# A change to a kernel

A Trainium2 kernel in raw Bass. Each change is traced through the code before it is run; then its result is given, and at the end why.

## The inputs

The reference program's inputs, by name, type and shape:

~~~text
x: float32 [16, 256, 128]
ctx_1024: float32 [16, 64, 128]
fside_BxSxS2_0: float32 [16, 256, 64]
mask_BxS2_ik0: int32 [16, 64]
mask_1x1xSxS2_ik0: int32 [1, 1, 256, 64]
mask_SxS2_bk1: bool [256, 64]
mask_BxS2_bf0: bool [16, 64]
g_xattn: float32 [4]
g_ffn: float32 [4]
L0_xattn_Wq_w: float32 [128, 128]
L0_xattn_Wq_b: float32 [128]
L0_xattn_Wk_w: float32 [128, 128]
L0_xattn_Wk_b: float32 [128]
L0_xattn_Wv_w: float32 [128, 128]
L0_xattn_Wv_b: float32 [128]
L0_xattn_Wo_w: float32 [128, 128]
L0_xattn_Wo_b: float32 [128]
L0_ffn_gate_w: float32 [8, 128]
L0_ffn_W1: float32 [8, 128, 512]
L0_ffn_b1: float32 [8, 512]
L0_ffn_W2: float32 [8, 512, 128]
L0_ffn_b2: float32 [8, 128]
L0_ffn_sW1: float32 [128, 512]
L0_ffn_sb1: float32 [512]
L0_ffn_sW2: float32 [512, 128]
L0_ffn_sb2: float32 [128]
L1_xattn_w_q: float32 [128, 128]
L1_xattn_b_q: float32 [128]
L1_xattn_w_k: float32 [128, 128]
L1_xattn_b_k: float32 [128]
L1_xattn_w_v: float32 [128, 128]
L1_xattn_b_v: float32 [128]
L1_xattn_w_o: float32 [128, 128]
L1_xattn_b_o: float32 [128]
L1_ffn_weight: float32 [128, 128]
L2_xattn_Wq: float32 [128, 128]
L2_xattn_bq: float32 [128]
L2_xattn_Wk: float32 [128, 128]
L2_xattn_bk: float32 [128]
L2_xattn_Wv: float32 [128, 128]
L2_xattn_bv: float32 [128]
L2_xattn_Wo: float32 [128, 128]
L2_xattn_bo: float32 [128]
L2_ffn_w_gate: float32 [128, 16]
L2_ffn_w_noise: float32 [128, 16]
L2_ffn_W1: float32 [16, 128, 256]
L2_ffn_b1: float32 [16, 256]
L2_ffn_W2: float32 [16, 256, 128]
L2_ffn_b2: float32 [16, 128]
L3_xattn_Wq: float32 [128, 128]
L3_xattn_bq: float32 [128]
L3_xattn_Wk: float32 [128, 128]
L3_xattn_bk: float32 [128]
L3_xattn_Wv: float32 [128, 128]
L3_xattn_bv: float32 [128]
L3_xattn_Wo: float32 [128, 128]
L3_xattn_bo: float32 [128]
L3_ffn_switch_w: float32 [128, 8]
L3_ffn_switch_b: float32 [8]
L3_ffn_w1: float32 [8, 128, 512]
L3_ffn_b1: float32 [8, 512]
L3_ffn_w2: float32 [8, 512, 128]
L3_ffn_b2: float32 [8, 128]
~~~

## The kernel

This version passes the check below. Parts that the changes do not touch are left out, as marked.

~~~python
from contextlib import ExitStack
import numpy as np
import concourse.bass as bass
from concourse import mybir
ALU = mybir.AluOpType
ACT = mybir.ActivationFunctionType
AXX = mybir.AxisListType.X
AXXY = mybir.AxisListType.XY
F32 = mybir.dt.float32
I32 = mybir.dt.int32
U32 = mybir.dt.uint32
U8 = mybir.dt.uint8
P = 128
B, S, SK, D = 16, 256, 64, 128
NH, DK = 16, 8
NT = B * S // P
CH = 4
NC = NT // CH
CT = CH * P
QT = S // P
GH = 4
NG = NH // GH
NP = NH // 2
LAYERS = 4
E0, F0 = 8, 512
CHOICES = (2, 1)
HT = NT // 2
HALF = tuple(c * HT + E0 - 1 for c in CHOICES)
GROUPS = tuple(2 * -(-tiles // CH) for tiles in HALF)
ROWS = max(GROUPS) // 2 * CT
# ... lines 31 to 40 left out
NV = 2 * DK + 2
VW = B * NP * NV
NS = 6
RT3 = 5 * HT * E0 + 2 * (HT // 2 + HT) * E0
# ... lines 45 to 48 left out
        self.sem, self.base = sem, base
# ... lines 50 to 68 left out
def build(nc, ins, out, sorted_x, sorted_y, sorted_z, token_y):
    ctx = ExitStack()
    with ctx:
# ... lines 72 to 75 left out
        def sem(name):
            return ctx.enter_context(nc.semaphore(name))
# ... lines 78 to 122 left out
        xrows = sb("xrows", [P, NT, D])
# ... lines 124 to 145 left out
        pen1, pkp = (xrows[:, k * NT // 4:(k + 1) * NT // 4, :].rearrange("p t d -> p (t d)").rearrange("p (b k) -> p b k", b=B) for k in range(2))
        fetched = xrows
# ... lines 148 to 158 left out
        rows = sb("rows", [P, NT * 2], I32)
# ... lines 160 to 170 left out
        fourT = xrows[:].rearrange("p t d -> p (t d)").rearrange("p (s k n) -> p s k n", s=2, k=4)
# ... lines 172 to 174 left out
        rows_high = xrows[:].rearrange("p t d -> p (t d)")[:, 0:(NC - LOW) * CH * ZW].rearrange("p (t d) -> p t d", d=ZW)
# ... lines 176 to 178 left out
        rt3 = [ctxz[:, h * RT3:h * RT3 + 5 * HT * E0].rearrange("p (k t e) -> p k t e", k=5, e=E0) for h in range(2)]
        upto3 = [ctxz[:, h * RT3 + 5 * HT * E0:(h + 1) * RT3].rearrange("p (k t e) -> p k t e", k=2, e=E0) for h in range(2)]
        ended3 = [ctxz[0:1, h * RT3 + 5 * HT * E0:h * RT3 + 5 * HT * E0 + HALF[1] * E0].rearrange("p (n e) -> p n e", e=E0) for h in range(2)]
        on = vraw[:].rearrange("p s d -> p (s d)")
        onT = attnT[:].rearrange("p s d -> p (s d)")
        rc = sb("rc", [P, NH, 2])
        lna = sb("lna", [P, 2, CH, 2])
        lnd = sb("lnd", [P, 2, CH])
        lnr = sb("lnr", [P, 2, CH])
        lnb = sb("lnb", [P, 2, CH])
        lna0 = sb("lna0", [P, NC // 2, CH, 2])
        lnd0, lnr0, lnb0, lnh0 = (sb(name, [P, NC // 2, CH]) for name in ("lnd0", "lnr0", "lnb0", "lnh0"))
        lnh = sb("lnh", [P, 2, CH])
        bvs = rden[:].rearrange("p s k -> p (s k)")
        psS = pb("psS", (P, NG, 512))
        psT = pb("psT")
        psM = pb("psM")
        psO = pb("psO", (P, 2, 512))
        psV, psB, psY = psO[:, 0, :], psO[:, 1, :], psM[:]
        moe_out = [psO, psS[:, 2:4, :]]
        ld = {n: sem("ld_" + n) for n in "x0 x1 first att0 ctx const attw mask ffn0 ffn1 ffn2 ffn3 gate zero blank".split()}
        def stages(prefix, steps, n):
            sems = {k: sem(f"{prefix}_{k}") for k in steps}
            return [{k: Count(sems[k], per_stage * before) for k, per_stage in steps.items()} for before in range(n)]
        ln = stages("ln", LN_STEPS, len(LN_PLACE))
        LN = {n: Stage(**ln[k]) for n, k in LN_PLACE.items()}
        AT = [Stage(**stages("att", ATT_STEPS, 1)[0])]
        FF = [Stage(**stages(f"ffn{n}", dict.fromkeys(names.split(), 0), 1)[0])
              for n, names in enumerate((FFN_NAMES, "", "", FFN_NAMES))]
        s_stat = sem("stats")
        s_rn = sem("rstd_steps")
        s_setup = sem("setup")
        s_pen = sem("penalties")
        s_tg = sem("tanh_gates")
        s_vz = sem("vblk_preset")
        s_bv = sem("value_bias_spread")
        s_add, s_max, s_shift = sem("biased"), sem("row_max"), sem("shifted")
        s_t, s_pT, s_pv = sem("probs_turned"), sem("probs_turned_kept"), sem("values_weighted")
        s_oT, s_oN, s_rc, s_on = sem("sums_kept"), sem("outputs_turned"), sem("sums_inverted"), sem("outputs_scaled")
        s_ont, s_onT, s_y, s_res = sem("heads_turned"), sem("heads_kept"), sem("projected"), sem("attention_added")
        s_qp, s_qT, s_s, s_kv = sem("queries"), sem("queries_kept"), sem("scores"), sem("keys_values_kept")
        s_first, s_part, s_bn1, s_bnq, s_bnf = sem("first_inverse_stds"), sem("half_chunks_combined"), sem("stats_after_experts"), sem("stats_for_queries"), sem("stats_for_ffn")
        s_lnp, s_xn = sem("norm_steps"), sem("normed")
        s_xq, s_xf = sem("normed_for_queries_kept"), sem("normed_for_ffn_kept")
        s_rstd = sem("inverse_stds")
        s_b0, s_bs = sem("first_bias_added"), sem("shared_bias_added")
        s_bx, s_b2 = sem("attention_bias_added"), sem("expert_bias_added")
        s_full, s_free = sem("shared_bank_filled"), sem("shared_bank_read")
        s_up, s_relu = sem("four_up"), sem("four_relu")
        s_one = sem("value_ones_preset")
        s_four = sem("four_setup")
        s_rt = [sem("route0")]
        s_lg = [sem("logits0")]
        s_gates = [sem("gates0"), sem("gates3")]
        s_half = [sem("route3_half0"), sem("route3_half1")]
        s_rank = [sem("ranks0")]
        s_cnt = [sem("one_hots0")]
        s_sc, s_xl, s_st, s_ga = ([[sem(f"{name}{r}_{s}") for s in range(2)] for r in range(2)]
                                  for name in ("scatter", "sorted_load", "sorted_store", "fetch"))
        s_dev, s_nr, s_nt, s_nk = sem("ffn0_deviations"), sem("ffn0_normed"), sem("ffn0_turned"), sem("ffn0_kept")
        s_token, s_ids = sem("tokens_set"), [sem(f"sorted_tokens_loaded{h}") for h in range(2)]
        s_ys, s_yl = [sem(f"outputs_scattered{k}") for k in range(YS)], [sem(f"outputs_loaded{k}") for k in range(NC // 2)]
        s_tw = sem("ternary_steps")
        s_ws = sem("ternary_sum")
        s_out = sem("out")
        block = ctx.enter_context(nc.Block())
        def tile_of(b, qt):
            return b * QT + qt
        def group_size(r, g):
            n = GROUPS[r] // 2
            return HALF[r] - (n - 1) * CH if g % n == n - 1 else CH
        def first_tile(r, g):
            n = GROUPS[r] // 2
            return g // n * HALF[r] + g % n * CH
        SINGLE = GROUPS[1] - 2
        def outputs_before(g):
            return min(g, SINGLE) + sum(group_size(1, k) for k in range(SINGLE, g))
        def moe_sync(sp_):
            q, n = FF[0], GROUPS[0] // 2
            def load(h, g, s, first):
                if not first:
                    sp_.wait_ge(*q.xgt(h * n + g - 1))
                sp_.dma_start(xg[:, s].rearrange("p (t d) -> p t d", t=CH), sorted_x[h][bass.ds(g * CT, CT), :].rearrange("(t p) d -> p t d", p=P)).then_inc(s_xl[0][s], 16)
            def store(h, g, s, size=CH):
                sp_.wait_ge(*q.ye(h * n + g + 1))
                sp_.dma_start(sorted_y[h][bass.ds(g * CT, size * P), :].rearrange("(t p) d -> p t d", p=P), yb[:, s, 0:size * P].rearrange("p (t d) -> p t d", t=size)).then_inc(s_st[0][s], 16)
            for h in range(2):
                sp_.wait_ge(s_sc[0][h], CHOICES[0] * HT * 16)
                for s in range(2):
                    load(h, s, s, h == 0)
                if h:
                    for s in range(2):
                        store(0, n - 2 + s, s, group_size(0, n - 2 + s))
                with sp_.Fori(1, n // 2) as i:
                    for s in range(2):
                        load(h, i * 2 + s, s, False)
                        store(h, i * 2 + s - 2, s)
            for s in range(2):
                store(1, n - 2 + s, s, group_size(0, n - 2 + s))
        def scattered(slot, g):
            return 16 * sum(group_size(1, k) for k in range(slot, g, YS))
        def last_moe_sync(sp_):
            q, n = FF[3], GROUPS[1] // 2
            def load(g):
                if g > 1:
                    sp_.wait_ge(*q.xgt(g - 1))
                sp_.dma_start(xg[:, g % 2].rearrange("p (t d) -> p t d", t=CH),
                              sorted_z[g // n][g % n * CT:(g % n + 1) * CT, 0:D].rearrange("(t p) d -> p t d", p=P)).then_inc(s_xl[1][g % 2], 16)
            def tokens_of(h):
                sp_.dma_start(ids[:, h, :], sorted_z[h][0:HALF[1] * P, D:D + 1].bitcast(I32).rearrange("(t p) o -> p (t o)", p=P), allow_slow_non_contiguous=True).then_inc(s_ids[h], 16)
            def outputs_of(h):
                for k in range(YS):
                    sp_.wait_ge(s_ys[k], scattered(k, (h + 1) * n))
                for cc in range(NC // 2):
                    sp_.dma_start(fetched[:, h * HT + cc * CH:h * HT + (cc + 1) * CH, :],
                                  token_y[h][cc * CT:(cc + 1) * CT, :].rearrange("(t p) d -> p t d", p=P)).then_inc(s_yl[cc], 16)
            for h in range(2):
                sp_.wait_ge(s_sc[1][h], HT * 16)
                load(h * n)
                load(h * n + 1)
                tokens_of(h)
                for g in range(2, n):
                    load(h * n + g)
                    if h and g == 3:
                        outputs_of(0)
            outputs_of(1)
        @block.sync
        def _(sp_):
            sp_.dma_start(ident[:], ins["ident"]).then_inc(ld["first"], 16)
            for h in range(2):
                sp_.dma_start(x[:, h * HT:(h + 1) * HT, :], ins["x"][h * HT * P:(h + 1) * HT * P].rearrange("(t p) d -> p t d", p=P)).then_inc(ld[f"x{h}"], 16)
            sp_.dma_start(wat[:, 0], ins["wat"][0].rearrange("w i o -> i w o")).then_inc(ld["att0"], 16)
            sp_.dma_start(hmask[:], ins["hmask"]).then_inc(ld["first"], 16)
            sp_.dma_start(bqk[:], ins["bqk"]).then_inc(ld["att0"], 16)
            sp_.wait_ge(s_setup, 2)
            for h in range(2):
                sp_.dma_start(bvh[64 * h:64 * h + 64, h * D // 2:(h + 1) * D // 2],
                              ins["bv"][h].partition_broadcast(P // 2)).then_inc(ld["att0"], 16)
            sp_.dma_start(bo0[:], ins["bo"][0].partition_broadcast(P)).then_inc(ld["att0"], 16)
            sp_.dma_start(bo[:], ins["bo"].partition_broadcast(1)).then_inc(ld["att0"], 16)
# ... lines 319 to 349 left out
            with sp_.Fori(0, ROWS // CT) as g:
                for h in range(2):
                    sp_.dma_start(sorted_x[h][bass.ds(g * CT, CT), :].rearrange("(t p) d -> p t d", p=P), zeros.rearrange("p (t d) -> p t d", t=CH)).then_inc(ld["zero"], 16)
# ... lines 353 to 365 left out
        def statistics(n, tile, count):
            for t in range(count):
                nc.vector.bn_stats(st[:, bass.ds(tile + t, 1), :], x[:, bass.ds(tile + t, 1), :]).then_inc(s_bn1 if n == 2 else s_stat, 1)
        def ln_vector(dve, n):
            q = LN[n]
            if n == 0:
                for h in range(2):
                    dve.wait_ge(ld[f"x{h}"], 16)
                    statistics(0, h * HT, HT)
# ... lines 375 to 396 left out
            for c in range(NC):
                for t in range(c * CH, c * CH + CH - 1):
                    op = nc.vector.tensor_scalar(xrows[:, t, :], x[:, t, :], mean[:, t:t + 1], y[:, t:t + 1], ALU.subtract, ALU.mult)
                op.then_inc(q.xn.sem, 1)
        def first_norm_scalar(act, evac_queries):
            q = LN[0]
            def normalise(c):
                t = c * CH + CH - 1
                nc.scalar.activation(xrows[:, t, :], x[:, t, :], ACT.Identity, bias=vr[:, 2, t:t + 1], scale=vr[:, 1, t:t + 1]).then_inc(q.xa.sem, 1)
# ... lines 406 to 421 left out
        def first_norm_tensor(pe, queries, scores):
            q = LN[0]
            def chunk(c):
# ... lines 425 to 428 left out
                for t in range(CH):
                    mm = nc.tensor.transpose(psO[:, c % 2, t * P:(t + 1) * P], xrows[:, c * CH + t, :], ident[:])
# ... lines 431 to 457 left out
        def normalise_chunk(act, c):
            act.wait_ge(s_dev, c + 1)
            for t in range(CH):
                op = nc.scalar.activation(xrows[:, c * CH + t, :], x[:, c * CH + t, :], ACT.Identity, bias=lnb[:, c % 2, t:t + 1], scale=lnr[:, c % 2, t:t + 1])
            op.then_inc(s_nr, 1)
        def turn_chunk(pe, c):
# ... lines 464 to 466 left out
            for t in range(CH):
                mm = nc.tensor.transpose(psT[:, t * P:(t + 1) * P], xrows[:, c * CH + t, :], ident[:])
# ... lines 469 to 479 left out
        def att_tensor(pe, l):
            q = AT[l]
            def queries(b):
                nc.tensor.matmul(psM[:, 0:S], wat[:, l, 0, :], xnT[:, bass.ds(b * S, S)], start=True, stop=True).then_inc(q.qp.sem, 1)
            def keys_values(b, s):
                nc.tensor.matmul(psM[:, S:S + SK], wat[:, l, 1, :], ctxz[:, bass.ds(b * 2 * SK + SK, SK)], start=True, stop=True)
                for h in range(2):
                    at = S + SK + h * D // 2
                    mm = nc.tensor.matmul(psM[:, at:at + D // 2], ctxz[:, b * 2 * SK + (1 - h) * SK:b * 2 * SK + (3 - h) * SK],
                                          wat[:, l, 2, h * D // 2:(h + 1) * D // 2], start=True, stop=True)
                mm.then_inc(q.kv.sem, 1)
            def keep_clock(bank, count):
                for _ in range(count):
# ... lines 493 to 618 left out
        def att_vector(dve, l):
# ... lines 620 to 634 left out
            def sum_rows(u, j, early):
# ... lines 636 to 639 left out
                rows = sp[:, j, :].rearrange("p (e k a) -> p k e a", e=2, a=NP)
                nc.vector.tensor_reduce(rd, rows, AXXY, ALU.add).then_inc(q.esum.sem, 1)
                dve.wait_ge(*q.esum(u + 1))
                nc.vector.reciprocal(rd, rd).then_inc(q.erec.sem, 1)
            def residual(u, qt, k):
# ... lines 645 to 647 left out
                xt = x[:, bass.ds(u, 1), :].rearrange("p a d -> p (a d)")
# ... lines 649 to 733 left out
        def route_vector(dve, added):
# ... lines 735 to 743 left out
            choices = [oh1, oh2][:CHOICES[r]]
# ... lines 745 to 761 left out
            h, g = HT // 2, E0 // 2
# ... lines 763 to 768 left out
            for d in (1, 2, 4, 8):
                step(nc.vector.tensor_tensor(upto[:, 1 - src, :, h:], upto[:, src, :, h:], upto[:, src, :, h - d:h + HT - d], ALU.add))
                src = 1 - src
            total = upto[:, src, :, h + HT - 1, :]
            many = tmp.rearrange("p t e -> p (t e)").rearrange("p (h e k) -> p h e k", h=2, e=E0)
            step(nc.vector.tensor_tensor(many, total.rearrange("p h e -> p h e ()").broadcast_to([P, 2, E0, HT]),
                                         first_row[:, 0:HT].rearrange("p (a c k) -> p a c k", a=1, c=1).broadcast_to([P, 2, E0, HT]), ALU.is_gt))
# ... lines 776 to 781 left out
            step(nc.vector.tensor_tensor(cnt4, ps[:, 0], upto[:, src, :, h - 1:h + HT - 1], ALU.add))
            for half in range(2):
                step(nc.vector.scalar_tensor_tensor(cnt4[:, half], tsum[:, st_, half, g - 1:g + E0 - 1].rearrange("p e -> p () e").broadcast_to([P, HT, E0]),
                                                    float(P), cnt4[:, half], ALU.mult, ALU.add))
            for k, oh in enumerate(choices):
                step(nc.vector.tensor_tensor(tmp, cnt, oh, ALU.mult))
                step(nc.vector.tensor_reduce(idx, tmp, AXX, ALU.add))
                step(nc.vector.tensor_copy(rows[:, 0:NT * CHOICES[r]].rearrange("p (t c) -> p t c", c=CHOICES[r])[:, :, k], idx))
# ... lines 790 to 827 left out
        def route_parts(dve, h):
# ... lines 829 to 834 left out
            m, sm, idx = (rs[:, k, h * HT:(h + 1) * HT] for k in range(3))
            upto, ended, ts = upto3[h], ended3[h], tsum[:, :, h]
            hh, g, src = HT // 2, E0 // 2, 0
            ps = psB[:, 0:2 * HT * E0].rearrange("p (w t e) -> p w t e", w=2, e=E0)
            def over(v):
                return v.rearrange("p (t e) -> p t e", e=1).broadcast_to([P, HT, E0])
            iota = iota8[:, :].rearrange("p (t e) -> p t e", t=1).broadcast_to([P, HT, E0])
# ... lines 842 to 849 left out
            def rank():
# ... lines 851 to 855 left out
                for d in (1, 2, 4, 8):
                    step(nc.vector.tensor_tensor(upto[:, 1 - src, hh:], upto[:, src, hh:], upto[:, src, hh - d:hh + HT - d], ALU.add))
                    src = 1 - src
                nc.vector.tensor_tensor(cnt, ps[:, 0], upto[:, src, hh - 1:hh + HT - 1], ALU.add).then_inc(s_free, 1)
                many = tmp.rearrange("p t e -> p (t e)").rearrange("p (e k) -> p e k", e=E0)
                step(nc.vector.tensor_tensor(many, upto[:, src, hh + HT - 1, :].rearrange("p e -> p e ()").broadcast_to([P, E0, HT]),
                                             first_row[:, 0:HT].rearrange("p k -> p () k").broadcast_to([P, E0, HT]), ALU.is_gt))
                step(nc.vector.tensor_reduce(ts[:, 0, g:], many, AXX, ALU.add))
            def place_rows():
# ... lines 865 to 869 left out
                step(nc.vector.scalar_tensor_tensor(cnt, ts[:, st_, g - 1:g + E0 - 1].rearrange("p e -> p () e").broadcast_to([P, HT, E0]),
# ... lines 871 to 873 left out
                step(nc.vector.tensor_copy(rows[:, h * HT:(h + 1) * HT], idx))
# ... lines 875 to 883 left out
            def gates():
# ... lines 885 to 887 left out
                step(nc.vector.tensor_scalar(pw[:, 0, h * HT:(h + 1) * HT], sm, tg[:, LAYERS + 3:LAYERS + 4], None, ALU.mult))
# ... lines 889 to 950 left out
        def moe_tensor(pe, r, norm_of_last=None, logits_of_last=None, ranks_of_second=None):
            q, nf = FF[3 * r], F0 // P
            def transpose_group(g):
                pe.wait_ge(s_xl[r][g % 2], (g // 2 + 1) * 16)
# ... lines 955 to 974 left out
                mm.then_inc(q.y.sem, 1)
            if r == 0:
                pe.wait_ge(s_rt[r], ROWS_AT[r])
                pe.wait_ge(*q.x(NC))
            transpose_group(0)
            last = None
            for g in range(GROUPS[r]):
                pe.wait_ge(*q.xgT(g + 1))
                for t in range(group_size(r, g)):
                    j = first_tile(r, g) + t
                    up(j, g % 2, t)
                    if last:
                        down(*last)
                    last = (j, g % 2, t)
                    if t == 0 and g > 1 and not (r and g >= SINGLE):
                        pe.wait_ge(*q.ye(g - 1))
                    if t == 1 and g + 1 < GROUPS[r]:
                        transpose_group(g + 1)
                    if r and j == 0:
                        norm_of_last(pe)
                    if r and j == 1:
                        logits_of_last(pe)
                    if r and j == RANK_TILE:
                        ranks_of_second(pe)
            down(*last)
        def moe_scalar(act, r, keep_last=None):
            q, nf = FF[3 * r], F0 // P
            func = ACT.Gelu if r == 0 else ACT.Gelu_apprx_tanh
            def evac_group(g):
                act.wait_ge(*q.xgt(g + 1))
                if g > 1:
                    act.wait_ge(*q.up(first_tile(r, g - 1)))
                nc.scalar.activation(xgT[:, g % 2, 0:group_size(r, g) * P], psT[:, 0:group_size(r, g) * P], ACT.Copy).then_inc(q.xgT.sem, 1)
            def gelu(j):
                act.wait_ge(*q.up(j + 1))
                if j > 1:
                    act.wait_ge(*q.y(j - 1))
                for f in range(nf):
                    op = nc.scalar.activation(hs[:, j % 2, f, :], psS[:, j % 2, f * P:(f + 1) * P], func, bias=b1copy[:, j % 4, f:f + 1])
                op.then_inc(q.act.sem, 1)
            evac_group(0)
            for g in range(GROUPS[r]):
                for t in range(group_size(r, g)):
                    gelu(first_tile(r, g) + t)
                    if r and g == t == 0:
                        keep_last(act)
                    if t == 1 and g + 1 < GROUPS[r]:
                        evac_group(g + 1)
        def combine(dve, r, h, cc):
            q, nch = FF[3 * r], CHOICES[r]
            c = h * (NC // 2) + cc
            dve.wait_ge(s_ga[r][cc % 2], (h * (NC // 4) + cc // 2 + 1) * nch * CH * 16)
            for n in range(nch):
                if n:
                    dve.wait_ge(*q.ix(c + 1))
                for t in range(CH):
                    xt = x[:, bass.ds(c * CH + t, 1), :].rearrange("p a d -> p (a d)")
                    y = fetched[:, (cc * CH + t) * nch + n, :] if nch == 2 else fetched[:, c * CH + t, :]
                    op = nc.vector.scalar_tensor_tensor(xt, y, pw[:, n, bass.ds(c * CH + t, 1)], xt, ALU.mult, ALU.add)
                op.then_inc(q.x.sem if n == nch - 1 else q.ix.sem, 1)
            if r == 0:
                dve.wait_ge(*q.x(NC + c + 1))
                statistics(2, c * CH, CH)
        def combine_last(dve, h, cc):
            dve.wait_ge(s_yl[cc], (h + 1) * 16)
            for t in range(h * HT + cc * CH, h * HT + (cc + 1) * CH):
                op = nc.vector.scalar_tensor_tensor(x[:, t, :], fetched[:, t, :], pw[:, 0, t:t + 1], x[:, t, :], ALU.mult, ALU.add)
            op.then_inc(FF[3].x.sem, 1)
        def moe_vector(dve, r, take_last=None, choose_second=None, rank_second=None, place_second=None, second_gates=None):
            l, nch = 3 * r, CHOICES[r]
            q = FF[l]
            def copy_weights(j):
                g = next(k for k in range(GROUPS[r]) if j < first_tile(r, k) + group_size(r, k))
                s, t = g % 2, j - first_tile(r, g)
                e = dve.value_load(expert[0:1, bass.ds(j, 1)], min_val=0, max_val=E0 - 1)
                if j > 3:
                    dve.wait_ge(*q.y(j - 3))
                if t == 0 and g > 1:
                    dve.wait_ge(*q.ye(outputs_before(g - 1) if r else g - 1))
                nc.vector.tensor_copy(wcopy[:, j % 4, 0].rearrange("p f n -> p (f n)"), w1[:, bass.ds(e, 1), :].rearrange("p a n -> p (a n)"))
                nc.vector.tensor_copy(b1copy[:, j % 4, :], b1[:, r, bass.ds(e, 1), :].rearrange("p a n -> p (a n)"))
                nc.vector.tensor_copy(b2copy[:, s, t, :], b2[:, bass.ds(e, 1), :].rearrange("p a n -> p (a n)"))
                nc.vector.tensor_copy(wcopy[:, j % 4, 1], w2[:, bass.ds(e, 1), :, :].rearrange("p a f n -> p (a f) n")).then_inc(q.copied.sem, 1)
            def output_of_one(g, t):
                n = group_size(1, g)
                dve.wait_ge(*q.y(first_tile(1, g) + t + 1))
                if t == 0:
                    dve.wait_ge(*q.copied(first_tile(1, g) + n))
                    dve.wait_ge(s_ys[g % YS], scattered(g % YS, g))
                nc.vector.tensor_tensor(yslots[g % YS][:, t * P:(t + 1) * P], moe_out[1][:, (first_tile(1, g) + t) % 2, t * P:(t + 1) * P], b2copy[:, g % 2, t, :], ALU.add).then_inc(q.ye.sem, 1)
            def outputs(g):
                s, n = g % 2, group_size(r, g)
                dve.wait_ge(*q.y(first_tile(r, g) + n))
                dve.wait_ge(*q.copied(first_tile(r, g) + n))
                if r:
                    if g >= YS:
                        dve.wait_ge(s_ys[g % YS], scattered(g % YS, g))
                    nc.vector.tensor_tensor(yslots[g % YS][:, 0:n * P], moe_out[r][:, s, 0:n * P], b2copy[:, s, 0:n].rearrange("p t d -> p (t d)"), ALU.add).then_inc(q.ye.sem, 1)
                    return
                if g > 1:
                    dve.wait_ge(s_st[r][s], g // 2 * 16)
                nc.vector.tensor_tensor(yb[:, s, 0:n * P], moe_out[r][:, s, 0:n * P], b2copy[:, s, 0:n].rearrange("p t d -> p (t d)"), ALU.add).then_inc(q.ye.sem, 1)
            if r:
                dve.wait_ge(ld["ffn3"], (2 * E0 + 1) * 16)
# ... lines 1079 to 1083 left out
            ahead = 4 if r else 3
            for j in range(ahead):
                copy_weights(j)
            if r:
                take_last()
                choose_second()
            n = GROUPS[r]
            m = n - (2 if r == 0 else 0) - NC // 2
            for g in range(n):
                if m <= g < m + NC // 2:
                    if r == 0 and g == m:
                        gates_vector(dve)
                    if r:
                        combine_last(dve, 0, g - m)
                    else:
                        combine(dve, 0, 0, g - m)
                if r and g >= SINGLE:
                    for t in range(group_size(r, g)):
                        for j in range(ahead, min(first_tile(r, g) + t + 4, 2 * HALF[r])):
                            copy_weights(j)
                            ahead = j + 1
                        output_of_one(g, t)
                    continue
                for j in range(ahead, min(first_tile(r, g) + group_size(r, g) + 3, 2 * HALF[r])):
                    copy_weights(j)
                    if r and j == PLACE_TILE:
                        place_second()
                    ahead = j + 1
                outputs(g)
                if r and g == 0:
                    rank_second()
            if r:
                second_gates()
                for cc in range(NC // 2):
                    combine_last(dve, 1, cc)
        def penalties(pool):
            pool.wait_ge(ld["mask"], 5 * 16)
            nc.gpsimd.tensor_scalar(pen1, mk1, 0.0, NEG, ALU.is_equal, ALU.mult).then_inc(s_pen, 1)
            nc.gpsimd.tensor_scalar(bias2[:], mk2[:], 0.0, NEG, ALU.is_equal, ALU.mult).then_inc(s_pen, 1)
            nc.gpsimd.tensor_scalar(pen3[:], mk3[:], NEG, None, ALU.mult).then_inc(s_pen, 1)
            nc.gpsimd.tensor_scalar(pkp, kp3[:], NEG, None, ALU.mult).then_inc(s_pen, 1)
            pool.wait_ge(s_pen, 4)
            for qt in range(QT):
                nc.gpsimd.tensor_tensor(bias1[:, :, qt, :], bias1[:, :, qt, :], pen1, ALU.add).then_inc(s_pen, 1)
                nc.gpsimd.tensor_tensor(bias3[:, :, qt, :], pkp, pen3[:, qt, :].rearrange("p (a k) -> p a k", a=1).broadcast_to([P, B, SK]),
                                        ALU.add).then_inc(s_pen, 1)
            pool.wait_ge(s_pen, 8)
        def fetch(pool, r, c, part):
            nch = CHOICES[r]
            nt, s, k = CH * nch, c % 2, c // 2
            if k and part[0] == 0:
                pool.wait_ge(s_ga[r][s], k * nt * 16)
            if r == 0 and c >= NC // 2 and part[0] == 0:
# ... lines 1137 to 1142 stand in the diff
                pool.wait_ge(s_st[r][s], (h + 1) * GROUPS[r] // 4 * 16)
            for cc in chunks:
                fetch(pool, r, h * (NC // 2) + cc, range(CH * CHOICES[r]))
        def moe_gpsimd(pool, r):
            spread_chunk(pool, NC - 1)
            pool.wait_ge(ld["ffn0"], (2 * (E0 + 1) + 1) * 16)
            nc.gpsimd.tensor_tensor(bs0[:], b2[:, E0, :], tg[:, LAYERS:LAYERS + 1].broadcast_to([P, D]), ALU.mult).then_inc(s_bs, 1)
            pool.wait_ge(s_bs, 1)
            for c in range(NC):
                pool.wait_ge(s_nr, c + 1)
                xc = x[:, c * CH:(c + 1) * CH, :]
                nc.gpsimd.tensor_tensor(xc, xc, bs0[:].rearrange("p (t d) -> p t d", t=1).broadcast_to([P, CH, D]), ALU.add).then_inc(s_bs, 1)
            pool.wait_ge(s_rt[r], ROWS_AT[r])
            pool.wait_ge(ld["zero"], 2 * ROWS // CT * 16)
            pool.wait_ge(ld["blank"], 3 * 16)
# ... lines 1158 to 1163 stand in the diff
            penalties(pool)
            fetch_half(pool, r, 0, range(NC // 2))
        def scatter_rows(pool, h, tiles):
            pool.wait_ge(s_half[h], RANKED)
            pool.wait_ge(s_token, 2)
            for t in tiles:
                k = h * HT + t
                row = rows_low[:, k, :] if k < LOW * CH else rows_high[:, k - LOW * CH, :]
                nc.gpsimd.indirect_dma_start(sorted_z[h], bass.IndirectOffsetOnAxis(rows[:, k:k + 1], 0), row, None).then_inc(s_sc[1][h], 16)
        def last_experts_gpsimd(pool):
            q, n = FF[3], GROUPS[1] // 2
            def scatter_outputs(g):
                if g % n == 0:
                    pool.wait_ge(s_ids[g // n], 16)
                for t in range(group_size(1, g)):
                    pool.wait_ge(*q.ye(outputs_before(g) + (t + 1 if g >= SINGLE else 1)))
                    nc.gpsimd.indirect_dma_start(token_y[g // n], bass.IndirectOffsetOnAxis(ids[:, g // n, g % n * CH + t:g % n * CH + t + 1], 0),
                                                 yslots[g % YS][:, t * P:(t + 1) * P], None).then_inc(s_ys[g % YS], 16)
            scatter_outputs(0)
            scatter_rows(pool, 1, range(HT))
            for g in range(1, 2 * n):
                scatter_outputs(g)
        def ternary_sum(dve):
            dve.wait_ge(ld["ffn1"], 16)
            nc.vector.tensor_reduce(wab[:, 0:1], wq4[:], AXX, ALU.add, apply_absolute_value=True).then_inc(s_tw, 1)
        def tern_prepare_vector(dve):
            dve.wait_ge(s_ws, 1)
            nc.vector.tensor_scalar(wab[:, 1:2], psM[:, 0:1], EPS, None, ALU.max).then_inc(s_tw, 1)
            dve.wait_ge(s_tw, 2)
            nc.vector.reciprocal(wab[:, 2:3], wab[:, 1:2]).then_inc(s_tw, 1)
            dve.wait_ge(s_tw, 3)
            nc.vector.tensor_scalar(wtn[:, 0], wq4[:], wab[:, 2:3], None, ALU.mult).then_inc(s_tw, 1)
            dve.wait_ge(s_tw, 4)
            nc.vector.tensor_scalar(wtn[:, 1], wtn[:, 0], 0.5, None, ALU.is_gt).then_inc(s_tw, 1)
            nc.vector.tensor_scalar(wtn[:, 0], wtn[:, 0], -0.5, None, ALU.is_lt).then_inc(s_tw, 1)
            dve.wait_ge(s_tw, 6)
            nc.vector.tensor_tensor(wtn[:, 0], wtn[:, 1], wtn[:, 0], ALU.subtract).then_inc(s_tw, 1)
            dve.wait_ge(s_tw, 7)
            nc.vector.tensor_scalar(wq4[:], wtn[:, 0], wab[:, 1:2], None, ALU.mult).then_inc(s_tw, 1)
        def setup_tensor(pe):
            pe.wait_ge(s_tw, 1)
            for l in range(1, LAYERS):
                at = psM[:, l * D:(l + 1) * D]
                nc.tensor.matmul(at, bvc[:, l - 1:l].broadcast_to([P, P]), wat[:, l, 3, :], start=True, stop=False)
                nc.tensor.matmul(at, ones1[:, :], bo[:, l, :], start=False, stop=True)
            nc.tensor.matmul(psM[:, 0:1], mmean[:, :], wab[:, 0:1], start=True, stop=True).then_inc(s_ws, 1)
        def setup_vector(dve):
            for l in range(1, LAYERS):
                nc.vector.tensor_scalar(bx[:, l - 1, :], psM[:, l * D:(l + 1) * D], tg[:, l:l + 1], None, ALU.mult).then_inc(s_four, 1)
                nc.vector.tensor_scalar(bkm[:, l - 1, :], hmask[:, :, 0], bqk[:, l, 1:2], None, ALU.mult).then_inc(s_four, 1)
            nc.vector.tensor_copy(ctx3[:, 2::2], ctx3[:, 1::2]).then_inc(s_four, 1)
# ... lines 1215 to 1217 left out
            at = 2 * (LAYERS - 1) + 1
            nc.vector.tensor_scalar(gc2[:, :], tg[:, LAYERS + 2:LAYERS + 3].broadcast_to([P, E2]), low * top, None, ALU.mult).then_inc(s_four, 1)
            dve.wait_ge(s_four, at + 1)
            nc.vector.tensor_scalar(gc2[:, 1:2], tg[:, LAYERS + 2:LAYERS + 3], top, None, ALU.mult).then_inc(s_four, 1)
            dve.wait_ge(s_four, at + 2)
# ... lines 1223 to 1225 left out
            for e in range(1, E2):
                dve.wait_ge(s_four, at + 2 + E2 + e)
# ... lines 1228 to 1306 left out
        for n in range(FIRST, FINAL):
            both = [(kind, c) for kind, c in (("query", query_norm(n)), ("ffn", ffn_norm(n))) if c is not None]
            for use in both:
                place[use] = sorted(c % NC for _, c in both).index(use[1] % NC)
        def vals(l, b, p):
            at = (b * NP + p) * NV
            return valsZ[l][:, at:at + 32]
# ... lines 1314 to 1322 left out
        def stream_tensor(pe):
# ... lines 1324 to 1346 left out
            def ranks(h):
# ... lines 1348 to 1350 left out
                nc.tensor.matmul(psB[:, 0:HT * E0], tri[:, :], oh, start=True, stop=True)
                nc.tensor.matmul(psB[:, HT * E0:2 * HT * E0], onesm[:, :], oh, start=True, stop=True).then_inc(s_full, 1)
# ... lines 1353 to 1380 left out
            def weigh_values(u):
# ... lines 1382 to 1388 left out
                for half in range(2):
                    for r in range(4):
                        p = 4 * half + r
                        at = (QT * qt + half) * P
                        mm = nc.tensor.matmul(psV[32 * r:32 * r + 32, at:at + P], vals(layer(n), n % B, p), pT[:, qt, p, :],
# ... lines 1394 to 1490 left out
        def stream_scalar(act):
# ... lines 1492 to 1497 left out
            def keep_values(l, g):
                act.wait_ge(s_full, turn["values", l, g] + 1)
                at = valsZ[l][:, 0:VW].rearrange("p (b a c) -> p b a c", b=B, c=NV)[:, g * 4:(g + 1) * 4]
                for e in range(2):
                    op = nc.scalar.activation(at[:, :, :, e * DK:(e + 1) * DK], psB.rearrange("p (b e a d) -> p e b a d", b=4, e=2, d=DK)[:, e],
# ... lines 1503 to 1577 left out
                    keep_probs(2 * n + 1, 1)
                if query_norm(n) is not None:
                    normalise(("query", query_norm(n)))
                if quick(normalise_ffn(n)):
                    normalise(("ffn", normalise_ffn(n)))
                if n == NB + 2:
                    gates_scalar(act, 0)
            def keep_last(act):
                keep_normed(("ffn", 3 * NC - 1))
            return keep_last
        def stream_vector(dve):
            def add_bias(u):
                n, qt = divmod(u, QT)
                l, b = layer(n), n % B
                dve.wait_ge(s_s, n + 1)
                if u >= NS:
                    dve.wait_ge(s_t, 2 * (u - NS) + 2)
                bias = bias2[:, qt, :] if l == 2 else (bias1 if l == 1 else bias3)[:, b, qt, :]
                nc.vector.tensor_tensor(ring[:, u % NS, :].rearrange("p (g h k) -> p g h k", g=NG, h=GH),
                                        psS[:, :, qt * 256:(qt + 1) * 256].rearrange("p g (h k) -> p g h k", h=GH),
                                        bias.rearrange("p k -> p () () k").broadcast_to([P, NG, GH, SK]), ALU.add).then_inc(s_add, 1)
            def row_max(u):
                dve.wait_ge(s_add, u + 1)
                if u > 3:
                    dve.wait_ge(s_shift, u - 3)
                nc.vector.tensor_reduce(mx[:, u % 4, 0:NH], ring[:, u % NS, :].rearrange("p (h k) -> p h k", k=SK), AXX, ALU.max).then_inc(s_max, 1)
            def scale_outputs(n):
                dve.wait_ge(s_oN, n + 1)
                groups = psV.rearrange("p (a c) -> p a c", c=32)
                nc.vector.reciprocal(rc[:, :, :], groups[:, :, 2 * DK:NV]).then_inc(s_rc, 1)
                dve.wait_ge(s_rc, n + 1)
                if n:
                    dve.wait_ge(s_ont, n)
                nc.vector.tensor_tensor(on.rearrange("p (a e d) -> p a e d", e=2, d=DK), groups[:, :, 0:2 * DK].rearrange("p a (e d) -> p a e d", e=2),
                                        rc[:, :, :].rearrange("p a e -> p a e ()").broadcast_to([P, NH, 2, DK]), ALU.mult).then_inc(s_on, 1)
            def add_attention(n):
                l, b = layer(n), n % B
                dve.wait_ge(s_y, n + 1)
                dve.wait_ge(s_bx, n // 2 + 1)
                xt = x[:, QT * b:QT * b + QT, :].rearrange("p a d -> p (a d)")
                nc.vector.scalar_tensor_tensor(xt, psY[:, 0:S], tg[:, l:l + 1], xt, ALU.mult, ALU.add).then_inc(s_res, 1)
                dve.wait_ge(s_res, n + 1)
                for t in range(QT * b, QT * b + QT):
                    nc.vector.bn_stats(st[:, t, :], x[:, t, :]).then_inc(s_bnf, 1)
            def take_logits(c):
                use, t = turn["logits", c], c % (NC // 2) * CH
                dve.wait_ge(s_full, use + 1)
                nc.vector.tensor_tensor(rt3[(c - 2 * NC) // (NC // 2)][:, 0, t:t + CH, :], psB[:, 0:CH * E0].rearrange("p (t e) -> p t e", e=E0),
                                        swb[:, :].rearrange("p e -> p () e").broadcast_to([P, CH, E0]), ALU.add).then_inc(s_free, 1)
            def combine_part(k):
                cc, tiles = k // 2, range(NT // 2 + 2 * k, NT // 2 + 2 * k + 2)
                dve.wait_ge(s_ga[0][cc % 2], (NC // 4 + cc // 2 + 1) * CHOICES[0] * CH * 16)
                for i in range(CHOICES[0]):
                    if i:
                        dve.wait_ge(s_part, 2 * k + 1)
                    for t in tiles:
                        op = nc.vector.scalar_tensor_tensor(x[:, t, :], fetched[:, (t - NT // 2) * CHOICES[0] + i, :], pw[:, i, t:t + 1], x[:, t, :], ALU.mult, ALU.add)
                    op.then_inc(s_part, 1)
                dve.wait_ge(s_part, 2 * k + 2)
                for t in tiles:
                    nc.vector.bn_stats(st[:, t, :], x[:, t, :]).then_inc(s_bn1, 1)
            def query_stats(c):
                for t in range(CH * c, CH * c + CH):
                    nc.vector.bn_stats(st[:, t, :], x[:, t, :]).then_inc(s_bnq, 1)
            def add_ternary(c):
                use = turn["ternary", c]
                dve.wait_ge(s_full, use + 1)
                xt = x[:, CH * c:CH * c + CH, :].rearrange("p a d -> p (a d)")
                nc.vector.scalar_tensor_tensor(xt, psB, tg[:, LAYERS + 1:LAYERS + 2], xt, ALU.mult, ALU.add).then_inc(s_free, 1)
                dve.wait_ge(s_free, use + 1)
                query_stats(c)
            def add_four(i):
                use, c = turn["down", i], i // 2
                dve.wait_ge(s_full, use + 1)
                dve.wait_ge(s_b2, c + 1)
                xt = x[:, CH * c:CH * c + CH, :].rearrange("p a d -> p (a d)")
                nc.vector.tensor_tensor(xt, psB, xt, ALU.add).then_inc(s_free, 1)
                if i % 2:
                    dve.wait_ge(s_free, use + 1)
                    query_stats(c)
            dve.wait_ge(*FF[0].ye(GROUPS[0]))
            for keep in (valsA, valsB):
                nc.vector.memset(keep[:, VW:VW + 32 - NV], 0.0)
                nc.vector.tensor_copy(keep[:, 0:VW].rearrange("p (a c) -> p a c", c=NV)[:, :, 2 * DK:NV],
                                      sel[:, :].rearrange("p e -> p () e").broadcast_to([P, B * NP, 2])).then_inc(s_one, 1)
            dve.wait_ge(s_pen, 8)
            choose, rank, place_rows, gates = route_parts(dve, 0)
            for n in range(FIRST, NB + 4):
                if 0 <= 2 * (n + AHEAD) - 2 < NU:
                    add_bias(2 * (n + AHEAD) - 2)
                    add_bias(2 * (n + AHEAD) - 1)
                    row_max(2 * (n + AHEAD) - 2)
                if 0 <= 2 * (n + AHEAD) - 1 < NU:
                    row_max(2 * (n + AHEAD) - 1)
                if logits_at(n) is not None and not quick(logits_at(n)):
                    take_logits(logits_at(n))
                if 0 <= n - 1 < NB:
                    scale_outputs(n - 1)
                if ternary_at(n) is not None:
                    add_ternary(ternary_at(n))
                if down_at(n) is not None:
                    add_four(down_at(n))
                if quick(logits_at(n)):
# ... lines 1681 to 1700 left out
        def stream_gpsimd(pool):
# ... lines 1702 to 1719 left out
            for n in range(FIRST, FINAL):
# ... lines 1721 to 1738 left out
                for c, m in fetch_at(n):
                    fetch(pool, 0, c, range(m, m + 1))
# ... lines 1741 to 1743 left out
        def _(pe):
# ... lines 1745 to 1753 left out
        def _(act):
# ... lines 1755 to 1764 left out
        def _(dve):
# ... lines 1766 to 1795 left out
        def _(pool):
# ... lines 1797 to 1804 left out
def kernel(**inputs):
# ... lines 1806 to 1819 left out
    blank[:, D] = (HT * P + np.arange(ROWS3)).astype(np.int32).view(np.float32)
    data = {
# ... lines 1822 to 1826 left out
        "wat": np.stack([np.stack([by_half(T(a[w.format(n)])) if n == "v" or n in "qk" and l == 0 else T(a[w.format(n)]) for n in "qkvo"]) for l, (w, _) in enumerate(att)]),
        "bqk": np.ascontiguousarray(np.stack([np.stack([a[b.format(n)] if l else by_half(a[b.format(n)]) for n in "qk"]) for l, (_, b) in enumerate(att)]).transpose(2, 0, 1)),
        "bv": by_half(a[att[0][1].format("v")]).reshape(2, D // 2),
        "bvc": np.ascontiguousarray(np.stack([a[b.format("v")] for _, b in att[1:]]).T),
        "bo": np.stack([a[b.format("o")] for _, b in att]),
# ... lines 1832 to 1850 left out
        "token": (np.arange(P)[:, None] + P * (np.arange(NT)[None, :] % HT)).astype(np.int32),
# ... lines 1852 to 1861 left out
    sorted_x, sorted_y = ([nc.dram_tensor(f"{name}{half}", (rows, D), F32, kind="Internal").ap() for half in range(2)] for name, rows in (("sorted_x", ROWS), ("sorted_y", max(HALF) * P)))
    sorted_z = [nc.dram_tensor(f"sorted_z{half}", (ROWS3, ZW), F32, kind="Internal").ap() for half in range(2)]
    token_y = [nc.dram_tensor(f"token_y{half}", (HT * P + ROWS3, D), F32, kind="Internal").ap() for half in range(2)]
    build(nc, ins, out, sorted_x, sorted_y, sorted_z, token_y)
    r = run_bass_kernel_spmd(nc, [{k + "_dram": v for k, v in data.items()}], core_ids=[0])
    return r.results[0]["out_dram"].reshape(B, S, D)
~~~

## The check

Each version is built for the chip and then run in the instruction-level simulator with its race detector on. The run must end, and the outputs must be finite and agree with the reference within bounds. A version can fail by a data race, a semaphore race, a deadlock, NaN or inf, wrong values, a read of memory that it has not written, or a refusal by the build. The simulator fills memory that was never written with NaN and refuses most reads of bytes that still belong to an earlier tile.

## Change 1, to the kernel above

~~~diff
--- before.py
+++ after.py
@@ -1137,6 +1137,8 @@
                 pool.wait_ge(*FF[0].x(NC + c - NC // 2 + 1))
             at = c * nt % NT
             for m in part:
+                if r == 0 and c < NC // 2 and m > 1:
+                    pool.wait_ge(s_ga[r][s], (k * nt + m - 1) * 16)
                 nc.gpsimd.indirect_dma_start(fetched[:, at + m, :], None, sorted_y[c // (NC // 2)], bass.IndirectOffsetOnAxis(rows[:, c * nt + m:c * nt + m + 1], 0)).then_inc(s_ga[r][s], 16)
         def fetch_half(pool, r, h, chunks):
             for s in range(2):
@@ -1158,6 +1160,9 @@
             for t in range(NT):
                 for m in range(CHOICES[0]):
                     at = t * CHOICES[0] + m
+                    landed = at % (CHOICES[0] * HT) - 1
+                    if landed > 0:
+                        pool.wait_ge(s_sc[0][t // HT], landed * 16)
                     nc.gpsimd.indirect_dma_start(sorted_x[t // HT], bass.IndirectOffsetOnAxis(rows[:, at:at + 1], 0), xrows[:, t, :], None).then_inc(s_sc[0][t // HT], 16)
             for h in range(2):
                 pool.wait_ge(s_sc[0][h], CHOICES[0] * HT * 16)
~~~

### Trace

1. Hunk 1 (`fetch`) adds, for r == 0, c < NC // 2 and m > 1, `pool.wait_ge(s_ga[r][s], (k * nt + m - 1) * 16)` before each gather DMA into `fetched` (= `xrows`). Hunk 2 (`moe_gpsimd`) adds `landed = at % (CHOICES[0] * HT) - 1` and, when it is positive, a wait on `s_sc[0][t // HT]` for `landed * 16` before each scatter into `sorted_x`. No buffer, shape or index of a DMA changes, and no increment is added or removed.

2. Constants: NT = 16*256/128 = 32, HT = 16, NC = 8, CH = 4, CHOICES[0] = 2. So `nt` = 8, and each half has CHOICES[0]*HT = 32 scatters. The old final waits are 32*16 = 512 on each `s_sc[0][h]`.

3. Can the scatter wait hang? At at = 0 and 1, landed is -1 and 0, so there is no wait. At at = 2 the wait is for 16 with two scatters issued (total 32). At at = 16 the wait is 240 with 256 issued. At at = 31 it is 480 with 496 issued. At at = 32, t = 16, the remainder is 0, the semaphore becomes `s_sc[0][1]` and landed is -1. At at = 63, landed = 30, again 480 out of 496. Every target lies below what is already issued on the same semaphore, so no deadlock.

4. Can the fetch wait hang? `fetch_half(pool, r, 0, range(NC // 2))` gives c = 0..3 with part = range(8). For c = 0, k = 0, s = 0: m = 2 waits 16 with 32 issued; m = 7 waits 96 with 112 issued. For c = 2, k = 1, the existing wait `k * nt * 16` = 128 is the full total. Then m = 2 waits (8+2-1)*16 = 144 with 160 issued, and m = 7 waits 224 with 240 issued. c = 1 and c = 3 do the same on `s_ga[0][1]`. All are reachable. For c >= 4 the condition is false.

5. Which increments meet the wait? At at = 2, DMAs 0 and 1 are both in flight on `s_sc[0][0]`, each to add 16, and nothing has waited between them. The wait asks for 16. DMA 0 alone may supply it, DMA 1 alone may supply it, or a mixture of engine completions from both. Does queue order settle it? The Trainium skill's page on DMA says two DMAs through the same engine are not ordered in completion, and that nothing orders DMAs across the 16 engines. It also warns that with two in flight on one semaphore a threshold below the total can pass before the earlier one has fully landed. So value 16 does not identify DMA 0. The same holds at at = 3: wait 32 with DMAs 0, 1 and 2 issued.

6. Is the ambiguity closed by a stronger wait somewhere in between? Between at = 0 and at = 2 only the t loop and the two `indirect_dma_start` calls run; neither DMA has its own semaphore. The next full-total wait is `pool.wait_ge(s_sc[0][h], CHOICES[0] * HT * 16)` after the loop, which comes too late. The neighbouring printed waits are of another kind: `k * nt * 16` in `fetch`, 512 in `moe_sync`, and `(h * (NC // 4) + cc // 2 + 1) * nch * CH * 16` in `combine`. Each is the sum of everything issued on its semaphore before any next batch there, and any such next batch begins only after Pool has seen the total. The added waits ask for one DMA less than is outstanding.

7. Does the data suffer? The scatters read `xrows` and `rows`, unchanged during the loop. The consumers still wait for 512, and the printed consumer `combine` still waits for the full 128 or 256. So the values stay right: the new waits only throttle. No data race or wrong value follows from them, and no unwritten read.

8. Legality: `wait_ge` on Pool with a plain integer is the form already used. `s_ga`, `s_sc`, `k`, `nt` and `m` are all defined before use.

9. Weighing: no hang, no data fault and no build fault appears. The fault is that the intermediate thresholds can be met by increments of different, unordered DMAs. It is met first at at = 2 in `moe_gpsimd`, on the first execution of the added wait, and repeats in `fetch`. With the race detector on, a semaphore race is expected; the remaining doubt is whether it treats one Pool queue's DMAs as ordered.

Verdict before the run: it fails with a semaphore race (chance of passing: 12 in 100).

### Result

The version failed with a semaphore race.

~~~text
SemaphoreRace: Pool (I-17705) waits for semaphore $217 scatter0_0 >= 16, which can be met by Pool (I-17699) (incremented it to 16) and also by Pool (I-17702) (incremented it to 32): on hardware the wait may pass after either.
~~~

## Trying a fix

Step 5 found it: scatter0_0 is `s_sc[0][0]`, and the Pool wait for 16 at `at` = 2 follows two scatters, I-17699 and I-17702, either of which can meet it. `fetch` repeats the slip. Each wait must ask for everything issued; waiting once per pair still bounds the flight.

~~~diff
--- before.py
+++ after.py
@@ -1138,6 +1138,6 @@
             at = c * nt % NT
             for m in part:
-                if r == 0 and c < NC // 2 and m > 1:
-                    pool.wait_ge(s_ga[r][s], (k * nt + m - 1) * 16)
+                if r == 0 and c < NC // 2 and m > 1 and m % 2 == 0:
+                    pool.wait_ge(s_ga[r][s], (k * nt + m) * 16)
                 nc.gpsimd.indirect_dma_start(fetched[:, at + m, :], None, sorted_y[c // (NC // 2)], bass.IndirectOffsetOnAxis(rows[:, c * nt + m:c * nt + m + 1], 0)).then_inc(s_ga[r][s], 16)
         def fetch_half(pool, r, h, chunks):
@@ -1161,6 +1161,6 @@
                 for m in range(CHOICES[0]):
                     at = t * CHOICES[0] + m
-                    landed = at % (CHOICES[0] * HT) - 1
-                    if landed > 0:
+                    landed = at % (CHOICES[0] * HT)
+                    if landed > 0 and m == 0:
                         pool.wait_ge(s_sc[0][t // HT], landed * 16)
                     nc.gpsimd.indirect_dma_start(sorted_x[t // HT], bass.IndirectOffsetOnAxis(rows[:, at:at + 1], 0), xrows[:, t, :], None).then_inc(s_sc[0][t // HT], 16)
~~~

Each added wait now equals the total issued on its semaphore: 2, 4, up to 30 scatters per half, and `k * nt + m` fetches at `m` = 2, 4, 6. Every later increment is ordered after that wait, so no other increment can meet it. All counts are reachable, and the final totals of 512, 128 and 256 are unchanged. A small risk remains in left-out lines that use these semaphores. Chance of passing: 95 in 100.

The patched version passed the check.

The pass confirms that scatter and fetch waits for the issued total raise no semaphore race; no run tested the `fetch` hunk alone, and the patched version was not run on a chip. The patch cures the fault. It gives up the sliding window: a pair drains before the next is issued on that semaphore. "Each wait must ask for everything issued" holds only while the DMAs share one semaphore and the ones beyond the count are ordered neither after the wait nor after the completion of those it counts.

## Why change 1 failed

The rule: a threshold below the total issued on a shared semaphore does not say which DMA landed, unless the DMAs beyond the threshold are ordered after the wait or after the completion of those it counts. By the DMA page of the Trainium skill nothing orders DMAs across the 16 engines. Before the change Pool waited only for totals here, 512 for each `s_sc[0][h]`.

On a chip the wait could pass early, but no printed data use rests on it: `sorted_x` is read after 512, and `combine` waits for its full total. The new wait only throttles, so wrong data is not expected; not run.

The trace in hindsight. The forecast before the first run was right. Steps 5 and 6 decided it: the wait asks for less than is outstanding, and no full-total wait stands in between. The counts of steps 3 and 4 hold, and they rule out a hang, not a race. The result settles the doubt of step 9 for this wait: the checker does not treat the increments of the two scatters issued from Pool on one semaphore as ordered. The waits in `fetch` are the same fault by the same count, but the failing run stopped first at the scatter.

To carry over. When a change throttles DMAs with a wait below the total already issued on a shared semaphore, count what is in flight at that wait. If more DMAs are in flight than the wait counts, and the others are ordered neither after the wait nor after the completion of the counted ones, the threshold names none of them; a wait for everything issued on that semaphore does, and placed once per pair it still lets two fly together.
